# A change to a kernel

A Trainium2 kernel in Tile. Each change is traced through the code before it is run; then its result is given, and at the end why.

## The inputs

The reference program's inputs, by name, type and shape:

~~~text
x: float32 [2, 512, 512]
ctx_512: float32 [2, 1024, 128]
L0_xattn_Wq: float32 [2048, 512]
L0_xattn_w_kc_q: float32 [16, 128, 384]
L0_xattn_w_kc_kv: float32 [16, 128, 128]
L0_xattn_W_qr: float32 [16, 384, 64]
L0_xattn_W_kr: float32 [16, 128, 64]
L0_xattn_Wo: float32 [512, 2048]
L0_ffn_gate_w: float32 [2048, 512]
L0_ffn_gate_b: float32 [2048]
L0_ffn_val_w: float32 [2048, 512]
L0_ffn_val_b: float32 [2048]
L0_ffn_out_w: float32 [512, 2048]
L0_ffn_out_b: float32 [512]
~~~

## The kernel

This version passes the check below. Parts that the changes do not touch are left out, as marked.

~~~python
from contextlib import ExitStack
import numpy as np
import concourse.bacc as bacc
import concourse.bass as bass
import concourse.tile as tile
from concourse import bass_isa, mybir
from concourse._compat import with_exitstack
from concourse.bass_utils import run_bass_kernel_spmd
from concourse.masks import make_identity
F32 = mybir.dt.float32
F32R = mybir.dt.float32r
F16 = mybir.dt.float16
BF16 = mybir.dt.bfloat16
I32 = mybir.dt.int32
AF = mybir.ActivationFunctionType
ALU = mybir.AluOpType
AX = mybir.AxisListType
B, S, L, DIM = 2, 512, 1024, 512
H, K, DC, DCQ, R = 16, 128, 128, 384, 64
HID = 4 * DIM
NT = B * S // 128
P = 128
WA = 4 * K + DCQ
WB = WA + 3 * R
WALL = WB + DC + DIM
MAGIC = 12582912.0
ATT = 2.0 ** 15
NP = 16
WARM = 36
FP = 4 * HID // NP
STEPS = [(2 * p + n, b) for p in range(6) for b in range(B) for n in range(2)]
STEPS += [(12, 0), (13, 0), (12, 1), (14, 0), (15, 0), (15, 1), (14, 1), (13, 1)]
NI = len(STEPS)
SPLITS = list(range(H)) + [13]
SPLIT = [h for h, _ in STEPS[:-1]] + [H]
ISSUE = {
    "accumulate": (
        760, 701, 693, 742, 895, 812, 888, 941, 1101, 1204, 1135, 1086, 1245, 1192, 1327, 1223, 1507, 1458, 1483,
        1536, 1600, 1682, 1718, 1649, 1875, 1884, 1925, 1993, 2022, 2044, 2148, 2129, 2303, 2327, 2389, 2521, 2468,
        2532, 2480, 2608, 2674, 2725, 2688, 2809, 2838, 2963, 3027, 2913, 3040, 3110, 3130, 3180, 3396, 3346, 3436,
        3372, 3253, 3243, 3245, 3228, 3474, 3461, 3463, 3458,
    ),
    "b_hi": (221, 477, 602, 719, 917, 1219, 1350, 1449, 1798, 1974, 2201, 2354, 2578, 2799, 2914, 3124),
    "b_lo": (273, 502, 613, 801, 969, 1290, 1357, 1546, 1802, 1998, 2250, 2375, 2588, 2829, 2979, 3171),
    "c_hi": (
        525, 611, 688, 776, 856, 987, 1043, 1142, 1303, 1368, 1438, 1558, 1668, 1800, 1849, 1990, 2107, 2209, 2285,
        2409, 2536, 2621, 2696, 2803, 2887, 2989, 3075, 3159, 3212, 3292, 3365, 3439,
    ),
    "c_lo": (
        528, 621, 697, 779, 866, 1003, 1053, 1147, 1308, 1375, 1440, 1571, 1670, 1823, 1861, 2004, 2121, 2217, 2291,
        2417, 2549, 2625, 2704, 2804, 2895, 2997, 3084, 3183, 3219, 3300, 3373, 3440,
    ),
    "e_hi": (
        288, 306, 354, 381, 410, 446, 481, 508, 537, 558, 575, 616, 641, 662, 681, 694, 724, 743, 770, 790, 819, 837,
        854, 881, 901, 925, 943, 972, 989, 1011, 1029, 1059, 1080, 1108, 1129, 1149, 1189, 1212, 1240, 1248, 1291,
        1309, 1337, 1356, 1394, 1417, 1446, 1472, 1502, 1527, 1551, 1579, 1596, 1627, 1647, 1675, 1698, 1722, 1754,
        1777, 1790, 1839, 1844, 1895, 1899, 1937, 1945, 1982, 2007, 2035, 2058, 2088, 2106, 2127, 2158, 2191, 2203,
        2229, 2253, 2275, 2302, 2329, 2353, 2371, 2400, 2423, 2451, 2475, 2510, 2539, 2552, 2577, 2611, 2627, 2657,
        2680, 2697, 2732, 2752, 2773, 2805, 2824, 2847, 2875, 2893, 2909, 2949, 2955, 2987, 2996, 3038, 3023, 3083,
        3092, 3122, 3141, 3160, 3174, 3216, 3234, 3264, 3277, 3316, 3318, 3342, 3354, 3376, 3389,
    ),
    "e_lo": (
        296, 319, 359, 382, 423, 465, 486, 519, 539, 573, 577, 623, 645, 666, 684, 703, 744, 745, 774, 798, 827, 839,
        863, 885, 911, 927, 946, 973, 1000, 1019, 1041, 1065, 1087, 1117, 1146, 1162, 1194, 1215, 1250, 1258, 1292,
        1324, 1339, 1374, 1408, 1420, 1451, 1481, 1505, 1534, 1557, 1581, 1616, 1630, 1654, 1688, 1704, 1726, 1759,
        1778, 1795, 1846, 1854, 1897, 1907, 1954, 1958, 1986, 2015, 2036, 2068, 2091, 2111, 2133, 2167, 2194, 2214,
        2238, 2267, 2282, 2317, 2332, 2357, 2379, 2402, 2428, 2455, 2484, 2515, 2541, 2569, 2591, 2618, 2635, 2661,
        2683, 2708, 2733, 2757, 2782, 2810, 2827, 2861, 2885, 2901, 2916, 2952, 2957, 2990, 3000, 3041, 3028, 3088,
        3103, 3126, 3145, 3162, 3185, 3221, 3241, 3271, 3281, 3317, 3321, 3352, 3357, 3386, 3393,
    ),
    "e_turn": (
        309, 366, 403, 414, 453, 497, 518, 523, 545, 599, 607, 638, 648, 683, 707, 729, 766, 771, 791, 813, 831, 857,
        892, 898, 926, 959, 962, 992, 1006, 1046, 1068, 1092, 1095, 1137, 1167, 1179, 1202, 1226, 1267, 1281, 1306,
        1330, 1363, 1385, 1444, 1456, 1465, 1512, 1523, 1548, 1565, 1612, 1629, 1644, 1678, 1711, 1721, 1751, 1766,
        1810, 1814, 1859, 1888, 1909, 1927, 1959, 1972, 2014, 2024, 2063, 2104, 2126, 2152, 2159, 2176, 2215, 2237,
        2256, 2273, 2311, 2351, 2359, 2387, 2401, 2432, 2467, 2476, 2504, 2523, 2568, 2598, 2605, 2649, 2651, 2666,
        2717, 2735, 2768, 2783, 2802, 2812, 2836, 2870, 2888, 2917, 2931, 2967, 2978, 2999, 3020, 3073, 3079, 3101,
        3127, 3144, 3166, 3195, 3201, 3231, 3260, 3286, 3289, 3332, 3334, 3359, 3371, 3404, 3407,
    ),
    "ff_end": (3673, 3641, 3766, 3719, 3813, 3812, 3816, 3821),
    "ff_gate": (
        3401, 3408, 3424, 3417, 3455, 3482, 3485, 3457, 3525, 3539, 3503, 3497, 3562, 3577, 3548, 3582, 3604, 3625,
        3634, 3611, 3668, 3674, 3652, 3642, 3693, 3725, 3688, 3715, 3754, 3767, 3772, 3745,
    ),
    "ff_hint": (
        3462, 3501, 3490, 3472, 3554, 3570, 3559, 3567, 3608, 3635, 3628, 3614, 3643, 3646, 3665, 3660, 3697, 3722,
        3703, 3709, 3741, 3768, 3747, 3753, 3770, 3782, 3788, 3778, 3801, 3804, 3803, 3802,
    ),
    "ff_hmax": (
        3418, 3435, 3445, 3438, 3469, 3498, 3505, 3489, 3563, 3568, 3593, 3585, 3596, 3620, 3617, 3623, 3645, 3658,
        3654, 3657, 3692, 3696, 3702, 3704, 3729, 3748, 3731, 3749, 3779, 3787, 3791, 3784,
    ),
    "ff_hround": (
# ... lines 94 to 341 left out
        2124, 2221, 2258, 2324, 2356, 2421, 2449, 2505, 2522, 2636, 2653, 2715, 2754, 2831, 2841, 2925, 2956, 3003,
        3016, 3097, 3102, 3224, 3238, 3305, 3322,
    ),
    "t_lo": (
        219, 317, 404, 501, 606, 734, 795, 919, 983, 1120, 1171, 1273, 1418, 1521, 1624, 1728, 1843, 1934, 2040, 2149,
        2246, 2347, 2438, 2528, 2645, 2747, 2858, 2947, 3022, 3119, 3229, 3312,
    ),
    "t_res": (
        210, 297, 397, 495, 594, 723, 786, 909, 963, 1089, 1165, 1261, 1386, 1501, 1617, 1715, 1829, 1928, 2029, 2135,
        2226, 2342, 2425, 2520, 2643, 2744, 2849, 2941, 3009, 3109, 3227, 3308,
    ),
    "val_all": (107,),
    "val_max": (85, 91),
    "val_part": (110, 114, 137, 142, 249, 255, 115, 125),
    "val_scale": (108,),
    "val_turn": (63, 130, 235, 101),
    "w_all": (1036, 1597, 2456),
    "w_clip": (
        1058, 1098, 1169, 1213, 1262, 1298, 1346, 1401, 1429, 1489, 1526, 1568, 1614, 1663, 1707, 1749, 1791, 1838,
        1879, 1913, 1979, 2023, 2081, 2134, 2182, 2223, 2262, 2316, 2339, 2395, 2441, 2489, 2527, 2566, 2600, 2641,
        2684, 2740, 2789, 2840, 2975, 3065, 3179, 3256, 3303, 3381, 3426, 3470,
    ),
    "w_gamma": (1045, 1733, 2502),
    "w_hi": (48, 106, 329, 445, 690, 802, 1096, 1210, 1485, 1634, 1976, 2084, 2334, 2501, 2663, 2792, 3060),
    "w_lo": (52, 116, 365, 468, 758, 811, 1112, 1246, 1547, 1672, 1996, 2123, 2398, 2525, 2711, 2801, 3112),
    "w_out": (415, 546, 661, 899, 1014, 1322, 1442, 1758, 1949, 2151, 2299, 2561, 2761, 2867, 3049, 3182),
    "w_round": (
        1055, 1097, 1163, 1206, 1254, 1293, 1336, 1387, 1423, 1484, 1522, 1563, 1601, 1651, 1706, 1738, 1768, 1820,
        1868, 1911, 1965, 2010, 2076, 2132, 2179, 2219, 2254, 2296, 2336, 2393, 2439, 2481, 2519, 2562, 2595, 2633,
        2679, 2727, 2777, 2828, 2966, 3029, 3170, 3237, 3294, 3378, 3422, 3466,
    ),
    "w_store": (
        1075, 1158, 1188, 1236, 1283, 1329, 1369, 1436, 1460, 1519, 1544, 1591, 1643, 1685, 1734, 1781, 1815, 1858,
        1905, 1939, 2006, 2061, 2115, 2160, 2202, 2244, 2304, 2326, 2374, 2433, 2471, 2513, 2560, 2596, 2644, 2665,
        2734, 2770, 2811, 2879, 3111, 3142, 3209, 3279, 3336, 3403, 3480, 3499,
    ),
    "w_sum": (
        305, 435, 494, 557, 636, 668, 704, 732, 780, 818, 842, 855, 897, 935, 1015, 1031, 1077, 1103, 1128, 1153,
        1203, 1228, 1269, 1310, 1344, 1371, 1406, 1445, 1474, 1500, 1524, 1549, 1582, 1608, 1650, 1674, 1691, 1724,
        1767, 1803, 1855, 1900, 1946, 1991, 2034, 2116, 2190, 2307,
    ),
    "w_tern": (
        1063, 1124, 1174, 1224, 1270, 1312, 1355, 1407, 1452, 1504, 1531, 1575, 1623, 1671, 1717, 1752, 1794, 1845,
        1892, 1933, 1995, 2037, 2086, 2137, 2188, 2234, 2263, 2318, 2368, 2415, 2454, 2500, 2534, 2567, 2606, 2660,
        2710, 2755, 2797, 2869, 2980, 3135, 3198, 3272, 3320, 3388, 3437, 3493,
    ),
    "w_total": (1034, 1566, 2320),
    "wk_hi": (12, 20),
    "wk_lo": (22, 24),
    "wo_hi": (430, 553, 667, 900, 1024, 1331, 1450, 1762, 1957, 2162, 2306, 2564, 2767, 2881, 3056, 3186),
    "wo_lo": (436, 562, 676, 905, 1027, 1376, 1469, 1774, 1964, 2173, 2319, 2584, 2791, 2890, 3066, 3214),
    "wr_hi": (43, 178, 393, 493, 748, 871, 1177, 1280, 1584, 1804, 2009, 2128, 2413, 2554, 2709, 2868, 3167),
    "wr_lo": (56, 196, 394, 579, 751, 923, 1180, 1300, 1586, 1809, 2013, 2138, 2446, 2565, 2721, 2912, 3172),
}
def sb(t):
    return t.bitcast(F32)
def keep_order(tc, instructions):
    last = {}
    for i in instructions:
        if i.engine in last:
            tc.add_manual_dep(
                i,
                last[i.engine].name,
                mybir.DependencyInfo(mybir.DependencyClass.NoSync, mybir.DependencyReason.DATA),
                reason="issue order",
            )
        last[i.engine] = i
@with_exitstack
def cross_attention_ffn(ctx: ExitStack, tc, x, ctxt, wall, wkr, tq, tk, fw, fbias, out):
    nc = tc.nc
    pool = lambda name, bufs, **kw: ctx.enter_context(tc.tile_pool(name=name, bufs=bufs, **kw))
    psc = pool("psc", 2, space=bass.MemoryType.PSUM)
    psb = pool("psb", 4, space=bass.MemoryType.PSUM)
    dram = pool("dram", 1, space=bass.MemoryType.DRAM)
    const = pool("const", 1)
    small = pool("small", 4)
    wspl, wop, kst, etp, cst, t1p, ep = (
        pool(n, b) for n, b in (("wspl", 2), ("wop", 4), ("kst", 2), ("etp", 3), ("cst", 4), ("t1p", 2), ("ep", 2))
    )
    late = {}
    def bank(name):
        return psb.tile([P, 512], F32, tag="bank", name=name)
    ident = const.tile([P, P], F32, name="ident")
    make_identity(nc, ident)
    warm = psc.tile([P, L], F32, tag="sc", name="warm")
    for n in range(WARM):
        nc.tensor.matmul(warm[:, 0:P], lhsT=ident, rhs=ident, start=True, stop=True)
    magic = const.tile([P, 2], F32, name="magic")
    nc.gpsimd.memset(magic[:, 0:1], MAGIC)
    nc.gpsimd.memset(magic[:, 1:2], -MAGIC)
    x1 = const.tile([P, NT, DIM], F32, name="x1")
    kvh = const.tile([P, B, L // P, DC], F16, name="kvh")
    kvl = const.tile([P, B, L // P, DC], F16, name="kvl")
    inv = const.tile([P, 1], F32, name="inv")
    fg = const.tile([P, 3], F32, name="fg")
    mv = const.tile([P, NT, 2], F32, name="mv")
    kd = [dram.tile([P, 2, B * L], F32, name=f"kd{p}") for p in range(H // 2)]
    fd = [dram.tile([P, 4 * HID], BF16, name=f"fd{n}") for n in range(3)]
    cosq = const.tile([P, 3, S], F32, tag="cosq", name="cosq")
    sinq = const.tile([P, 3, S], F32, tag="sinq", name="sinq")
    hidh = [const.tile([P, 4, S], F32R, tag=f"hidh{b}", name=f"hidh{b}") for b in range(B)]
    hidl = [const.tile([P, 4, S], F32R, tag=f"hidl{b}", name=f"hidl{b}") for b in range(B)]
    plan = []
    issue = {name: iter(places) for name, places in ISSUE.items()}
    def at(fn, *args):
        plan.append((next(issue[fn.__name__]), fn, args))
    raw, wsp, wbs, wos, keys = {}, {}, {}, {}, {}
    qs, up, cs, us, hs, ls, rs, ts, sc, sm, es, ets, mx, cc, pj = ({} for _ in range(15))
    fs, ft, fo, fsum, fgw = {}, {}, {}, {}, {}
    def load_a(u):
        raw[u, 0] = const.tile([P, WB], F32, tag="rawa", name=f"rawa{u}")
        nc.sync.dma_start(raw[u, 0], wall[SPLITS[u], :, 0:WB])
    def load_b(h):
        raw[h, 1] = const.tile([P, WALL - WB], F32, tag="rawb", name=f"rawb{h}")
        nc.sync.dma_start(raw[h, 1], wall[h, :, WB:])
    def key_direct(i, q):
        if q == 0:
            keys[i] = kst.tile([P, L], F32R, tag="ks", name=f"ks{i}")
        r = i * 64
        for n in range(2):
            nc.sync.dma_start(sb(keys[i][n * 64:n * 64 + 64, block(q)]), sb(k2[0, q][n][r:r + 64, :]))
    def load_keys(i):
        h, b = STEPS[i]
        r = (h % 2) * 64
        cols = slice(b * L, (b + 1) * L)
        k = keys[i] = kst.tile([P, L], F32R, tag="ks", name=f"ks{i}")
        nc.sync.dma_start(sb(k[0:64, :]), kd[h // 2][r:r + 64, 0, cols])
        nc.sync.dma_start(sb(k[64:128, :]), kd[h // 2][r:r + 64, 1, cols])
    def w_hi(u):
        w = [wspl.tile([P, WA], F32R, tag=t, name=f"{t}{u}") for t in ("whi", "wlo")]
        wsp[u] = w
        nc.gpsimd.tensor_scalar(w[0], raw[u, 0][:, 0:WA], 1.0, 0.0, ALU.mult, ALU.add)
    def w_lo(u):
        nc.gpsimd.tensor_tensor(wsp[u][1], raw[u, 0][:, 0:WA], sb(wsp[u][0]), ALU.subtract)
    def wr_raw(u):
        return raw[u, 0][:, WA:WB].rearrange("p (c r) -> p c r", c=3)
    def wr_hi(u):
        wsp[u, 2] = wspl.tile([P, 3, 2 * R], F32R, tag="wr", name=f"wr{u}")
        nc.scalar.copy(wsp[u, 2][:, :, 0:R], wr_raw(u))
    def wr_lo(u):
        w = wsp[u, 2]
        nc.gpsimd.tensor_tensor(w[:, :, R:2 * R], wr_raw(u), sb(w[:, :, 0:R]), ALU.subtract)
    def b_hi(h):
        wbs[h] = [const.tile([P, DC + DIM], F32R, tag=t, name=f"{t}{h}") for t in ("bh", "bl")]
        nc.scalar.copy(wbs[h][0], raw[h, 1])
    def b_lo(h):
        nc.gpsimd.tensor_tensor(wbs[h][1], raw.pop((h, 1)), sb(wbs[h][0]), ALU.subtract)
    def w_out(h):
        bh, bl = wbs.pop(h)
        ps = bank(f"wops{h}")
        for n, (a, c) in enumerate(((bh, bh), (bh, bl), (bl, bh))):
            nc.tensor.matmul(ps, lhsT=a[:, 0:DC], rhs=c[:, DC:], start=n == 0, stop=n == 2)
        wos[h] = [ps]
    def wo_hi(h):
        wos[h] += [wop.tile([P, DIM], F32R, tag=t, name=f"{t}{h}") for t in ("woh", "wol")]
        nc.scalar.activation(wos[h][1], wos[h][0], AF.Copy, scale=inv)
    def wo_lo(h):
        ps, hi, lo = wos[h]
        nc.vector.scalar_tensor_tensor(lo, ps, inv, sb(hi), ALU.mult, ALU.subtract)
    def q_down(i, c):
        h, b = STEPS[i]
        whi, wlo = wsp[SPLIT[i]]
        if c == 0:
            qs[i] = [bank(f"qps{i}")]
        for n, (a, m) in enumerate(((whi, hidh), (whi, hidl), (wlo, hidh))):
            nc.tensor.matmul(
                qs[i][0], lhsT=a[:, c * K:(c + 1) * K], rhs=m[b][:, c, :],
                start=c == 0 and n == 0, stop=c == 3 and n == 2,
            )
    def q_hi(i):
        qs[i].append(late["qk"].tile([P, S], F32R, tag="qh", name=f"qh{i}"))
        nc.scalar.copy(qs[i][1], qs[i][0])
    def q_lo(i):
        qs[i].append(late["qk"].tile([P, S], F32R, tag="ql", name=f"ql{i}"))
        nc.vector.tensor_tensor(qs[i][2], qs[i][0], sb(qs[i][1]), ALU.subtract)
    def q_up(i, j):
        whi, wlo = wsp[SPLIT[i]]
        _, qh, ql = qs[i]
        ps = up[i, j] = bank(f"ups{i}_{j}")
        wc = slice(4 * K + j * P, 4 * K + (j + 1) * P)
        for n, (a, m) in enumerate(((whi, qh), (whi, ql), (wlo, qh))):
            nc.tensor.matmul(ps, lhsT=a[:, wc], rhs=m, start=n == 0, stop=n == 2)
    def rot_copy(i, j):
        cs[i, 1 - j] = late["cp"].tile([P, S], F32, tag="c", name=f"c{i}_{j}")
        nc.scalar.copy(cs[i, 1 - j], up[i, j])
    def rot_half(i, half):
        if (i, 2) not in cs:
            cs[i, 2] = late["cp"].tile([P, S], F32, tag="c", name=f"c{i}_2")
        d, s = (slice(0, 64), slice(64, 128)) if half == 0 else (slice(64, 128), slice(0, 64))
        nc.scalar.copy(cs[i, 2][d, :], up[i, 2][s, :])
    def rot_cos(i, j):
        us[i, j] = late["up"].tile([P, S], F32, tag="u", name=f"u{i}_{j}")
        nc.vector.tensor_tensor(us[i, j], up[i, j], cosq[:, j, :], ALU.mult)
    def rot_sin(i, j):
        nc.gpsimd.tensor_tensor(cs[i, j], cs[i, j], sinq[:, j, :], ALU.mult)
    def rot_add(i, j):
        nc.gpsimd.tensor_tensor(us[i, j], us[i, j], cs.pop((i, j)), ALU.add)
    def rot_hi(i, j):
        hs[i, j] = late["hp"].tile([P, S], F32R, tag="h", name=f"h{i}_{j}")
        nc.scalar.copy(hs[i, j], us[i, j])
    def rot_lo(i, j):
        ls[i, j] = late["lp"].tile([P, S], F32R, tag="l", name=f"l{i}_{j}")
        nc.gpsimd.tensor_tensor(ls[i, j], us.pop((i, j)), sb(hs[i, j]), ALU.subtract)
    def q_rank(i, n):
        j = (1, 0, 2)[n]
        if n == 0:
            rs[i] = bank(f"rps{i}")
        for m, t in enumerate((hs.pop((i, j)), ls.pop((i, j)))):
            nc.tensor.matmul(rs[i], lhsT=wsp[SPLIT[i], 2][:, j, :], rhs=t, start=n == 0 and m == 0, stop=n == 2 and m == 1)
    def t_hi(i, half):
        if i not in ts:
            ts[i] = [t1p.tile([P, S], F32R, tag=t, name=f"{t}_{i}") for t in ("t1", "t2")]
        nc.scalar.copy(ts[i][0][half * 64:half * 64 + 64, :], rs[i][0:64, :])
    def t_res(i):
        t1, t2 = ts[i]
        nc.vector.tensor_tensor(t2[64:128, :], rs[i][0:64, :], sb(t1[0:64, :]), ALU.subtract)
    def t_lo(i):
        t2 = ts[i][1]
        nc.vector.tensor_tensor(t2[0:64, :], sb(t2[64:128, :]), rs[i][64:128, :], ALU.add)
    def score(i, st):
        t1, t2 = ts[i]
        rows = slice(st * P, (st + 1) * P)
        ps = sc[i, st] = psc.tile([P, L], F32, tag="sc", name=f"sc{i}_{st}")
        for n, (a, p) in enumerate(((t1, P), (t2, 64))):
            for c in range(2):
                cols = slice(c * 512, (c + 1) * 512)
                nc.tensor.matmul(ps[:, cols], lhsT=a[0:p, rows], rhs=keys[i][0:p, cols], start=n == 0, stop=n == 1)
    def s_max(i, st):
        m = sm[i, st] = small.tile([P, 3], F32, tag="m", name=f"m{i}_{st}")
        nc.vector.tensor_reduce(m[:, 0:1], sc[i, st], AX.X, ALU.max, negate=True)
    def s_exp(i, st):
        m, ps = sm[i, st], sc[i, st]
        nc.scalar.activation(ps, ps, AF.Exp, bias=m[:, 0:1], accum_out=m[:, 1:2])
    def s_scale(i, st):
        m = sm[i, st]
        nc.vector.tensor_scalar(m[:, 2:3], m[:, 1:2], 1.0 / ATT, None, ALU.mult)
    def s_recip(i, st):
        m = sm[i, st]
        nc.vector.reciprocal(m[:, 2:3], m[:, 2:3])
    def e_hi(i, st):
        e = es[i, st] = ep.tile([P, 2, L], F16, tag="e", name=f"e{i}_{st}")
        nc.scalar.activation(e[:, 0, :], sc[i, st], AF.Copy, scale=sm[i, st][:, 2:3])
    def e_lo(i, st):
        e = es[i, st]
        m = sm.pop((i, st))
        nc.vector.scalar_tensor_tensor(e[:, 1, :], sc.pop((i, st)), m[:, 2:3], e[:, 0, :], ALU.mult, ALU.subtract)
    def e_turn(i, st):
        if st % 2 == 0:
            ets[i, st // 2] = etp.tile([P, 16, 2 * P], F16, tag="et", name=f"et{i}_{st}")
        half = slice((st % 2) * P, (st % 2) * P + P)
        nc.sync.dma_start_transpose(ets[i, st // 2][:, :, half], es.pop((i, st)).rearrange("p a l -> p (a l)"))
    def mix(i, q):
        b, half = STEPS[i][1], q // 4
        if q == 0:
            mx[i] = bank(f"mps{i}")
        ps, et = mx[i][:, half * 256:(half + 1) * 256], ets[i, half]
        for c in (q % 4 * 2, q % 4 * 2 + 1):
            for n, (a, m) in enumerate(((kvh, 0), (kvh, 8), (kvl, 0))):
                nc.tensor.matmul(ps, lhsT=a[:, b, c, :], rhs=et[:, m + c, :], start=c == 0 and n == 0, stop=c == 7 and n == 2)
    def c_hi(i):
        cc[STEPS[i]] = [cst.tile([P, S], F32R, tag=t, name=f"{t}{i}") for t in ("ch", "cl")]
        nc.scalar.copy(cc[STEPS[i]][0], mx[i])
    def c_lo(i):
        ch, cl = cc[STEPS[i]]
        nc.vector.tensor_tensor(cl, mx.pop(i), sb(ch), ALU.subtract)
    def project(pair, b, st):
        ps = pj[pair, b, st] = bank(f"pps{pair}_{b}_{st}")
        rows = slice(st * P, (st + 1) * P)
        m = 0
        for h in [x for x, y in STEPS if y == b][2 * pair:2 * pair + 2]:
            ch, cl = cc[h, b]
            _, woh, wol = wos[h]
            for a, w in ((ch, woh), (ch, wol), (cl, woh)):
                nc.tensor.matmul(ps, lhsT=a[:, rows], rhs=w, start=m == 0, stop=m == 5)
                m += 1
    def accumulate(pair, b, st):
        t = b * 4 + st
        nc.vector.tensor_tensor(x1[:, t, :], pj.pop((pair, b, st)), x1[:, t, :], ALU.add)
    def load_sum(f):
        fs[f] = const.tile([P, FP], F32, tag="fs", name=f"fs{f}")
        nc.sync.dma_start(fs[f], fw[f // NP][:, f % NP * FP:(f % NP + 1) * FP])
    def w_sum(f):
        w, p = f // NP, f % NP
        if p == 0:
            fsum[w] = small.tile([P, NP], F32, tag="fsum", name=f"fsum{w}", bufs=1)
        nc.scalar.activation(fs[f], fs[f], AF.Abs, accum_out=fsum[w][:, p:p + 1])
        fs.pop(f)
    def w_total(w):
        fgw[w] = small.tile([P, 4], F32, tag="fgw", name=f"fgw{w}", bufs=2)
        nc.vector.tensor_reduce(fgw[w][:, 0:1], fsum[w], AX.X, ALU.add)
    def w_all(w):
        nc.gpsimd.partition_all_reduce(fgw[w][:, 1:2], fgw[w][:, 0:1], P, bass_isa.ReduceOp.add)
    def w_gamma(w):
        g = fgw[w]
        nc.vector.tensor_scalar(g[:, 2:3], g[:, 1:2], 1.0 / (4 * HID * P), 1e-5, ALU.mult, ALU.max)
        nc.vector.reciprocal(g[:, 3:4], g[:, 2:3])
        nc.vector.tensor_scalar(fg[:, w:w + 1], g[:, 2:3], 1.0 / 127.0, None, ALU.mult)
    def load_tern(f):
        ft[f] = const.tile([P, FP], F32, tag="ft", name=f"ft{f}")
        nc.sync.dma_start(ft[f], fw[f // NP][:, f % NP * FP:(f % NP + 1) * FP])
    def w_round(f):
        nc.gpsimd.tensor_scalar(ft[f], ft[f], fgw[f // NP][:, 3:4], MAGIC, ALU.mult, ALU.add)
    def w_clip(f):
        nc.vector.tensor_scalar(ft[f], ft[f], MAGIC - 1.0, MAGIC + 1.0, ALU.max, ALU.min)
    def w_tern(f):
        fo[f] = const.tile([P, FP], BF16, tag="fo", name=f"fo{f}")
        nc.gpsimd.tensor_scalar(fo[f], ft.pop(f), 1.0, -MAGIC, ALU.mult, ALU.add)
    def w_store(f):
        nc.sync.dma_start(fd[f // NP][:, f % NP * FP:(f % NP + 1) * FP], fo.pop(f))
    rln, nms = {}, {}
    def scratch(t, n):
        return const.tile([P, DIM], F32, tag="ft" if n == 1 else "fs", name=f"junk{n}_{t}")
    def ln_stats(t):
        st = small.tile([P, 6], F32, name=f"bn{t}", tag="bn")
        nc.vector.bn_stats(st, x1[:, t, :])
        nc.vector.bn_aggr(mv[:, t, :], st)
    def ln_sum(t, n):
        nc.scalar.activation(scratch(t, n), x1[:, t, :], AF.Copy, accum_out=mv[:, t, 1:2])
    def ln_mean(b, n):
        m = slice(b * 4, b * 4 + 4)
        nms[b, n] = small.tile([P, 4], F32, name=f"nm{n}_{b}", tag="nm", bufs=2)
        nc.vector.tensor_scalar(mv[:, m, 0], mv[:, m, 1], 1.0 / DIM, None, ALU.mult)
        nc.vector.tensor_scalar(nms[b, n], mv[:, m, 1], -1.0 / DIM, None, ALU.mult)
    def ln_square(t, n):
        nc.scalar.activation(
            scratch(t, n), x1[:, t, :], AF.Square, bias=nms[t // 4, n][:, t % 4:t % 4 + 1], accum_out=mv[:, t, 1:2]
        )
    def ln_eps(b, n):
        rln[b, n] = [small.tile([P, 4], F32, name=f"{s}{n}_{b}", tag=s, bufs=2) for s in ("lnv", "lns", "lny", "lnt", "lnb")]
        scale = 1.0 if (b, n) == (0, 1) else 1.0 / DIM
        nc.vector.tensor_scalar(rln[b, n][0], mv[:, b * 4:b * 4 + 4, 1], scale, 1e-5, ALU.mult, ALU.add)
    def ln_sqrt(b, n):
        nc.scalar.activation(rln[b, n][1], rln[b, n][0], AF.Sqrt)
    def ln_rstd(b, n):
        v, s, y, t, nb = rln[b, n]
        nc.vector.reciprocal(y, s)
        nc.vector.tensor_tensor(t, y, y, ALU.mult)
        nc.vector.tensor_tensor(t, t, v, ALU.mult)
        nc.vector.tensor_scalar(t, t, -0.5, 1.5, ALU.mult, ALU.add)
        nc.vector.tensor_tensor(y, y, t, ALU.mult)
        nc.vector.scalar_tensor_tensor(nb, mv[:, b * 4:b * 4 + 4, 0], -1.0, y, ALU.mult, ALU.mult)
    def ln_apply(dst, t, n):
        c = slice(t % 4, t % 4 + 1)
        r, nb = rln[t // 4, n][2][:, c], rln[t // 4, n][4][:, c]
        if n == 2 or t % 2:
            nc.scalar.activation(dst, x1[:, t, :], AF.Identity, bias=nb, scale=r)
        else:
            nc.vector.tensor_scalar(dst, x1[:, t, :], mv[:, t, 0:1], r, ALU.subtract, ALU.mult)
    hid, hps = {}, {}
    def load_x(t):
        nc.sync.dma_start(x1[:, t, :], x[t * P:(t + 1) * P, :])
    def hid_norm(t):
        hid[t] = t1p.tile([P, DIM], F32, tag="t2", name=f"hid{t}")
        ln_apply(hid[t], t, 1)
    def hid_turn(t):
        hps[t] = bank(f"hidps{t}")
        for c in range(4):
            nc.tensor.transpose(hps[t][:, c * P:(c + 1) * P], hid[t][:, c * P:(c + 1) * P], ident)
    def hid_part(t, lo):
        pv = hps[t].rearrange("p (c s) -> p c s", c=4)
        b, cols = t // 4, slice(t % 4 * P, (t % 4 + 1) * P)
        if lo:
            nc.vector.tensor_tensor(hidl[b][:, :, cols], pv, sb(hidh[b][:, :, cols]), ALU.subtract)
        else:
            nc.scalar.copy(hidh[b][:, :, cols], pv)
    setup = ExitStack()
    s1 = setup.enter_context(tc.tile_pool(name="set", bufs=1))
    ca = s1.tile([P, B * L], F32, name="ca")
    cw = s1.tile([P, B * L], F32, name="cw")
    ck = s1.tile([P, 2, L], F32, name="ck")
    wk = kst.tile([P, H * R], F32, tag="ks", name="wk")
    kvt = [ep.tile([P, L], F32, tag="e", name=f"kvt{b}") for b in range(B)]
    khi, klo = ([wop.tile([P, 512], F32R, tag=t, name=f"{t[2]}k{q}") for q in range(4)] for t in ("woh", "wol"))
    wkp = etp.tile([P, 2, H * R], F32R, tag="et", name="wkp")
    kps, k2 = {}, {}
    def block(q):
        return slice(q * 512, (q + 1) * 512)
    def load_table(j):
        nc.sync.dma_start(ck[:, :, block(j)], tk[:, :, block(j)])
    def load_ctx(q):
        nc.sync.dma_start(ca[:, block(q)], ctxt[:, block(q)])
    def load_swapped(q):
        nc.sync.dma_start(cw[0:64, block(q)], ctxt[64:128, block(q)])
        nc.sync.dma_start(cw[64:128, block(q)], ctxt[0:64, block(q)])
    def kv_sin(q):
        nc.gpsimd.tensor_tensor(cw[:, block(q)], cw[:, block(q)], ck[:, 1, block(q % 2)], ALU.mult)
    def kv_cos(q):
        nc.vector.tensor_tensor(kvt[q // 2][:, block(q % 2)], ca[:, block(q)], ck[:, 0, block(q % 2)], ALU.mult)
    def kv_add(q):
        t = kvt[q // 2][:, block(q % 2)]
        (nc.gpsimd if q % 2 else nc.vector).tensor_tensor(t, t, cw[:, block(q)], ALU.add)
    def kv_hi(q):
        nc.scalar.copy(khi[q], kvt[q // 2][:, block(q % 2)])
    def kv_lo(q):
        nc.vector.tensor_tensor(klo[q], kvt[q // 2][:, block(q % 2)], sb(khi[q]), ALU.subtract)
    def load_wk():
        nc.sync.dma_start(wk, wkr)
    def load_cos():
        nc.sync.dma_start(cosq, tq[:, 0])
    def load_sin():
        nc.sync.dma_start(sinq, tq[:, 1])
    wkc = (slice(0, 256), slice(256, H * R))
    def wk_hi(j):
        nc.scalar.copy(wkp[:, 0, wkc[j]], wk[:, wkc[j]])
    def wk_lo(j):
        nc.gpsimd.tensor_tensor(wkp[:, 1, wkc[j]], wk[:, wkc[j]], sb(wkp[:, 0, wkc[j]]), ALU.subtract)
    def key_make(p, q):
        kps[p, q] = bank(f"kps{p}_{q}")
        for n, (a, c) in enumerate(((0, khi), (0, klo), (1, khi))):
            nc.tensor.matmul(kps[p, q], lhsT=wkp[:, a, p * P:(p + 1) * P], rhs=c[q], start=n == 0, stop=n == 2)
    def key_hi(p, q):
        k2[p, q] = [cst.tile([P, 512], F32R, tag="ch", name=f"kh{p}_{q}")]
        nc.scalar.copy(k2[p, q][0], kps[p, q])
    def key_lo(p, q):
        k2[p, q].append(cst.tile([P, 512], F32R, tag="cl", name=f"kl{p}_{q}"))
        nc.vector.tensor_tensor(k2[p, q][1], kps[p, q], sb(k2[p, q][0]), ALU.subtract)
    def key_store(p, q):
        for n in range(2):
            nc.sync.dma_start(kd[p][:, n, block(q)], sb(k2[p, q][n]))
    am = small.tile([P, 8], F32, name="am", bufs=1)
    vps = {}
    def val_max(b):
        nc.vector.tensor_reduce(am[:, b:b + 1], kvt[b], AX.X, ALU.max, apply_absolute_value=True)
    def val_all():
        nc.gpsimd.partition_all_reduce(am[:, 2:4], am[:, 0:2], P, bass_isa.ReduceOp.max)
    def val_scale():
        nc.vector.scalar_tensor_tensor(am[:, 4:5], am[:, 2:3], 1e-30, am[:, 3:4], ALU.max, ALU.max)
        nc.vector.tensor_scalar(am[:, 5:6].bitcast(I32), am[:, 4:5].bitcast(I32), 0x7F800000, None, ALU.bitwise_and)
        nc.vector.tensor_scalar(am[:, 6:7], am[:, 5:6], 2.0 ** -14, None, ALU.mult)
        nc.vector.reciprocal(am[:, 7:8], am[:, 6:7])
        nc.vector.tensor_scalar(inv, am[:, 6:7], 1.0 / ATT, None, ALU.mult)
    def val_turn(q):
        vps[q] = bank(f"vps{q}")
        for c in range(4):
            o = q % 2 * 512 + c * P
            nc.tensor.transpose(vps[q][:, c * P:(c + 1) * P], kvt[q // 2][:, o:o + P], ident)
    def val_part(q, lo):
        dst = slice((q % 2) * 4, (q % 2) * 4 + 4)
        pv = vps[q].rearrange("p (c d) -> p c d", c=4)
        hi = kvh[:, q // 2, dst, :]
        if lo:
            nc.vector.scalar_tensor_tensor(kvl[:, q // 2, dst, :], pv, am[:, 7:8], hi, ALU.mult, ALU.subtract)
        else:
            nc.scalar.activation(hi, pv, AF.Copy, scale=am[:, 7:8])
    def more_space():
        setup.close()
        for n, b in (("qk", 1), ("cp", 2), ("up", 2), ("hp", 3), ("lp", 3)):
            late[n] = pool(n, b)
    fy, fq, fqt, fam, fsc, gps, gs, vs, hd, ha, hq, ht, ops = ({} for _ in range(13))
    wg, wv, wo, bias = [], [], [], {}
    def load_ff(n):
        tags = ("hidh0", "hidl0") if n == 0 else ("hidh1", "hidl1")
        for c, tag in enumerate(tags):
            t = const.tile([P, 2, HID], BF16, tag=tag, name=f"ffw{n}{c}")
            nc.sync.dma_start(t, fd[n][:, c * 2 * HID:(c + 1) * 2 * HID].rearrange("p (c f) -> p c f", c=2))
            (wg, wv)[n].append(t)
    def load_ff_out(c):
        t = etp.tile([P, 8, DIM], BF16, tag="et", name=f"ffo{c}")
        nc.sync.dma_start(t, fd[2][:, c * 8 * DIM:(c + 1) * 8 * DIM].rearrange("p (c f) -> p c f", c=8))
        wo.append(t)
    def load_bias():
        for n, tag in enumerate(("cosq", "sinq")):
            t = const.tile([P, 3, 512], F32, tag=tag, name=f"bias{n}")
            nc.sync.dma_start(t.rearrange("p c f -> p (c f)"), fbias[:, n * HID:n * HID + 1536].to_broadcast((P, 1536)))
            for j in range(3):
                bias[n, j] = t[:, j, :]
        t = const.tile([P, 2, 512], F32, tag="rawa", name="bias2")
        for n in range(2):
            nc.sync.dma_start(t[:, n, :], fbias[:, n * HID + 1536:(n + 1) * HID].to_broadcast((P, 512)))
            bias[n, 3] = t[:, n, :]
        bias[2] = const.tile([P, DIM], F32, tag="rawb", name="bias3")
        nc.sync.dma_start(bias[2], fbias[:, 2 * HID:].to_broadcast((P, DIM)))
    def ff_norm(t):
        n, tag = ("hp", "h") if t % 2 else ("lp", "l")
        fy[t] = late[n].tile([P, DIM], F32, tag=tag, name=f"fy{t}")
        ln_apply(fy[t], t, 2)
    def ff_max(t):
        b = t // 4
        if b not in fam:
            fam[b] = small.tile([P, 4], F32, tag="fam", name=f"fam{b}", bufs=2)
        nc.vector.tensor_reduce(fam[b][:, t % 4:t % 4 + 1], fy[t], AX.X, ALU.max, apply_absolute_value=True)
    def ff_scales(b):
        fsc[b] = small.tile([P, 3, 4], F32, tag="fsc", name=f"fsc{b}", bufs=2)
        nc.vector.tensor_scalar(fam[b], fam[b], 1e-5, None, ALU.max)
        nc.vector.reciprocal(fsc[b][:, 2, :], fam[b])
        for n in range(2):
            nc.vector.tensor_scalar(fsc[b][:, n, :], fam[b], fg[:, n:n + 1], None, ALU.mult)
        nc.vector.tensor_scalar(fsc[b][:, 2, :], fsc[b][:, 2, :], 127.0, None, ALU.mult)
    def ff_round(t):
        nc.scalar.activation(fy[t], fy[t], AF.Identity, bias=magic[:, 0:1], scale=fsc[t // 4][:, 2, t % 4:t % 4 + 1])
    def ff_int(t):
        n, tag = ("hp", "h") if t % 2 else ("lp", "l")
        fq[t] = late[n].tile([P, DIM], BF16, tag=tag, name=f"fq{t}")
        nc.gpsimd.tensor_scalar(fq[t], fy.pop(t), 1.0, -MAGIC, ALU.mult, ALU.add)
    def ff_turn(t):
        if t % 2 == 0:
            fqt[t] = late["qk"].tile([P, 2, 4, P], BF16, tag="qh" if t % 4 else "ql", name=f"fqt{t}")
            fqt[t + 1] = fqt[t][:, 1]
            fqt[t] = fqt[t][:, 0]
        nc.sync.dma_start_transpose(fqt[t], fq.pop(t))
    def ff_residual(t):
        nc.gpsimd.tensor_tensor(x1[:, t, :], x1[:, t, :], bias[2], ALU.add)
    def ff_in(t, j, n):
        if n == 0:
            gps[t, j] = psc.tile([P, L], F32, tag="sc", name=f"gv{t}_{j}")
        w = (wg, wv)[n]
        for c in range(4):
            nc.tensor.matmul(
                gps[t, j][:, n * 512:(n + 1) * 512], lhsT=fqt[t][:, c, :], rhs=w[c // 2][:, c % 2, block(j)],
                start=c == 0, stop=c == 3,
            )
    def ff_gate(t, j):
        gs[t, j] = late["cp"].tile([P, 512], F32, tag="c", name=f"g{t}_{j}")
        s = fsc[t // 4][:, 0, t % 4:t % 4 + 1]
        nc.vector.scalar_tensor_tensor(gs[t, j], gps[t, j][:, 0:512], s, bias[0, j], ALU.mult, ALU.add)
    def ff_silu(t, j):
        nc.scalar.activation(gs[t, j], gs[t, j], AF.Silu)
    def ff_value(t, j):
        vs[t, j] = late["up"].tile([P, 512], F32, tag="u", name=f"v{t}_{j}")
        s = fsc[t // 4][:, 1, t % 4:t % 4 + 1]
        nc.vector.scalar_tensor_tensor(vs[t, j], gps[t, j][:, 512:1024], s, bias[1, j], ALU.mult, ALU.add)
    def ff_prod(t, j):
        hd[t, j] = cst.tile([P, 512], F32, tag="ch" if j % 2 else "cl", name=f"hd{t}_{j}")
        e = nc.vector if (t, j) == (NT - 1, 3) else nc.gpsimd
        e.tensor_tensor(hd[t, j], gs.pop((t, j)), vs.pop((t, j)), ALU.mult)
    def ff_hmax(t, j):
        if t not in ha:
            ha[t] = small.tile([P, 8], F32, tag="ha", name=f"ha{t}", bufs=4)
        nc.vector.tensor_reduce(ha[t][:, j:j + 1], hd[t, j], AX.X, ALU.max, apply_absolute_value=True)
    def ff_hscale(t):
        a = ha[t]
        nc.vector.tensor_reduce(a[:, 4:5], a[:, 0:4], AX.X, ALU.max)
        nc.vector.tensor_scalar(a[:, 5:6], a[:, 4:5], 1e-5, None, ALU.max)
        nc.vector.reciprocal(a[:, 6:7], a[:, 5:6])
        nc.vector.tensor_scalar(a[:, 7:8], a[:, 5:6], fg[:, 2:3], None, ALU.mult)
        nc.vector.tensor_scalar(a[:, 6:7], a[:, 6:7], 127.0, None, ALU.mult)
    def ff_hround(t, j):
        if t == NT - 1 and j < 2:
            nc.vector.tensor_scalar(hd[t, j], hd[t, j], ha[t][:, 6:7], MAGIC, ALU.mult, ALU.add)
        else:
            nc.scalar.activation(hd[t, j], hd[t, j], AF.Identity, bias=magic[:, 0:1], scale=ha[t][:, 6:7])
    def turns(t):
        return 2 if t == NT - 1 else 1
    def ff_hint(t, j):
        if t not in hq:
            hq[t] = kst.tile([P, HID], BF16, tag="ks", name=f"hq{t}")
        h = hd.pop((t, j))
        if j < 2:
            e = nc.vector if t == NT - 1 else nc.gpsimd
            e.tensor_scalar(hq[t][:, block(j)], h, 1.0, -MAGIC, ALU.mult, ALU.add)
        else:
            nc.scalar.activation(hq[t][:, block(j)], h, AF.Identity, bias=magic[:, 1:2])
    def ff_hturn(t, n):
        if n == 0:
            ht[t] = ep.tile([P, 16, P], BF16, tag="e", name=f"ht{t}")
        c = 16 // turns(t)
        nc.sync.dma_start_transpose(ht[t][:, n * c:(n + 1) * c, :], hq[t][:, n * c * P:(n + 1) * c * P])
    def ff_out(t, n):
        if n == 0:
            ops[t] = bank(f"fops{t}")
        for c in range(n * 4, n * 4 + 4):
            nc.tensor.matmul(ops[t], lhsT=ht[t][:, c, :], rhs=wo[c // 8][:, c % 8, :], start=c == 0, stop=c == 15)
    def ff_end(t):
        fy[t] = t1p.tile([P, DIM], F32, tag="t1", name=f"of{t}")
        nc.vector.scalar_tensor_tensor(fy[t], ops[t], ha[t][:, 7:8], x1[:, t, :], ALU.mult, ALU.add)
    def ff_store(t):
        nc.sync.dma_start(out[t * P:(t + 1) * P, :], fy.pop(t))
    for t in range(NT):
        at(load_x, t)
# ... lines 911 to 990 left out
def _table(length, dim):
    e = np.arange(0, dim, 2, dtype=np.float32) / np.float32(dim)
    inv = np.float32(1.0) / np.power(10000.0, e.astype(np.float64)).astype(np.float32)
    f = (np.arange(length, dtype=np.float32)[:, None] * inv[None, :]).astype(np.float32).astype(np.float64)
    sgn = np.where(np.arange(dim) < dim // 2, -1.0, 1.0)[:, None]
    cos = np.repeat(np.cos(f), 2, axis=-1).T
    sin = np.repeat(np.sin(f), 2, axis=-1).T * sgn
    return cos.astype(np.float32), sin.astype(np.float32)
def kernel(**inp):
# ... lines 1000 to 1012 left out
    fw = [
        a[n].T.reshape(-1, P, a[n].shape[0]).transpose(1, 0, 2).reshape(P, 4 * HID)
        for n in ("L0_ffn_gate_w", "L0_ffn_val_w", "L0_ffn_out_w")
    ]
    fbias = np.concatenate([a["L0_ffn_gate_b"], a["L0_ffn_val_b"], a["L0_ffn_out_b"]])[None, :]
    arrays = {"x": x, "ctxt": ctxt, "wall": wall, "wkr": wkr, "tq": tq, "tk": tk, "fg": fw[0], "fv": fw[1], "fo": fw[2], "fb": fbias}
    arrays = {k: np.ascontiguousarray(v) for k, v in arrays.items()}
    nc = bacc.Bacc("TRN2", target_bir_lowering=False, num_devices=1)
    d = {k: nc.dram_tensor(f"in_{k}", v.shape, mybir.dt.from_np(v.dtype), kind="ExternalInput").ap() for k, v in arrays.items()}
    out = nc.dram_tensor("out", (B * S, DIM), F32, kind="ExternalOutput").ap()
# ... lines 1023 to 1027 left out
~~~

## The check

Each version is built for the chip and then run in the instruction-level simulator with its race detector on. The run must end, and the outputs must be finite and agree with the reference within bounds. A version can fail by a data race, a semaphore race, a deadlock, NaN or inf, wrong values, a read of memory that it has not written, or a refusal by the build. The simulator fills memory that was never written with NaN and refuses most reads of bytes that still belong to an earlier tile. Tile gives a tile its slot at its first write; tiles of one tag take their slots in the order in which the code first writes them, while other ready work may be reordered; a deadlock over slots is found when the kernel is built.

## Change 1, to the kernel above

~~~diff
--- before.py
+++ after.py
@@ -3,7 +3,7 @@
 import concourse.bacc as bacc
 import concourse.bass as bass
 import concourse.tile as tile
-from concourse import bass_isa, mybir
+from concourse import mybir
 from concourse._compat import with_exitstack
 from concourse.bass_utils import run_bass_kernel_spmd
 from concourse.masks import make_identity
@@ -426,9 +426,10 @@
     warm = psc.tile([P, L], F32, tag="sc", name="warm")
     for n in range(WARM):
         nc.tensor.matmul(warm[:, 0:P], lhsT=ident, rhs=ident, start=True, stop=True)
-    magic = const.tile([P, 2], F32, name="magic")
+    magic = const.tile([P, 3], F32, name="magic")
     nc.gpsimd.memset(magic[:, 0:1], MAGIC)
     nc.gpsimd.memset(magic[:, 1:2], -MAGIC)
+    nc.gpsimd.memset(magic[:, 2:3], 1.0)
     x1 = const.tile([P, NT, DIM], F32, name="x1")
     kvh = const.tile([P, B, L // P, DC], F16, name="kvh")
     kvl = const.tile([P, B, L // P, DC], F16, name="kvl")
@@ -630,10 +631,11 @@
         fgw[w] = small.tile([P, 4], F32, tag="fgw", name=f"fgw{w}", bufs=2)
         nc.vector.tensor_reduce(fgw[w][:, 0:1], fsum[w], AX.X, ALU.add)
     def w_all(w):
-        nc.gpsimd.partition_all_reduce(fgw[w][:, 1:2], fgw[w][:, 0:1], P, bass_isa.ReduceOp.add)
+        fgw[w, 1] = bank(f"wgp{w}")
+        nc.tensor.matmul(fgw[w, 1][:, 0:1], lhsT=fgw[w][:, 0:1].to_broadcast((P, P)), rhs=magic[:, 2:3], start=True, stop=True)
     def w_gamma(w):
         g = fgw[w]
-        nc.vector.tensor_scalar(g[:, 2:3], g[:, 1:2], 1.0 / (4 * HID * P), 1e-5, ALU.mult, ALU.max)
+        nc.vector.tensor_scalar(g[:, 2:3], fgw.pop((w, 1))[:, 0:1], 1.0 / (4 * HID * P), 1e-5, ALU.mult, ALU.max)
         nc.vector.reciprocal(g[:, 3:4], g[:, 2:3])
         nc.vector.tensor_scalar(fg[:, w:w + 1], g[:, 2:3], 1.0 / 127.0, None, ALU.mult)
     def load_tern(f):
@@ -763,10 +765,16 @@
     def val_max(b):
         nc.vector.tensor_reduce(am[:, b:b + 1], kvt[b], AX.X, ALU.max, apply_absolute_value=True)
     def val_all():
-        nc.gpsimd.partition_all_reduce(am[:, 2:4], am[:, 0:2], P, bass_isa.ReduceOp.max)
+        amp = psc.tile([P, L], F32, tag="sc", name="amp")
+        nc.vector.memset(am[:, 3:4], 0.0)
+        nc.vector.tensor_tensor(am[:, 2:3], am[:, 0:1], am[:, 1:2], ALU.max)
+        nc.tensor.transpose(amp[0:1, 0:P], am[:, 2:3], ident)
+        nc.vector.tensor_reduce(am[0:1, 4:5], amp[0:1, 0:P], AX.X, ALU.max)
+        nc.vector.tensor_scalar(am[0:1, 4:5], am[0:1, 4:5], 1e-30, None, ALU.max)
+        nc.vector.tensor_scalar(am[0:1, 3:4].bitcast(I32), am[0:1, 4:5].bitcast(I32), 0x7F800000, None, ALU.bitwise_and)
+        nc.tensor.matmul(amp[:, P:P + 1], lhsT=am[:, 3:4].to_broadcast((P, P)), rhs=ident[:, 0:1], start=True, stop=True)
+        nc.vector.tensor_copy(am[:, 5:6], amp[:, P:P + 1])
     def val_scale():
-        nc.vector.scalar_tensor_tensor(am[:, 4:5], am[:, 2:3], 1e-30, am[:, 3:4], ALU.max, ALU.max)
-        nc.vector.tensor_scalar(am[:, 5:6].bitcast(I32), am[:, 4:5].bitcast(I32), 0x7F800000, None, ALU.bitwise_and)
         nc.vector.tensor_scalar(am[:, 6:7], am[:, 5:6], 2.0 ** -14, None, ALU.mult)
         nc.vector.reciprocal(am[:, 7:8], am[:, 6:7])
         nc.vector.tensor_scalar(inv, am[:, 6:7], 1.0 / ATT, None, ALU.mult)
~~~

### Trace

1. The diff, in order.
 - The import drops `bass_isa`.
 - `magic` grows from [P, 2] to [P, 3] (4 bytes per partition more), with a GpSimd memset of column 2 to 1.0.
 - `w_all(w)` drops the GpSimd reduce, opens `bank(f"wgp{w}")` in `psb` (tag "bank", 4 slots), and issues a matmul into column 0.
 - `w_gamma(w)` reads that PSUM column through `fgw.pop((w, 1))`.
 - `val_all` drops the GpSimd reduce, opens `amp` in `psc` (tag "sc", 2 slots), and runs five Vector operations, a transpose, a matmul and a copy.
 - `val_scale` loses its first two lines and starts from `am[:, 5:6]`.

2. Import and constant. The two removed calls were the printed uses of `bass_isa.ReduceOp`; the kernel is partly left out, so hidden uses cannot be excluded. `magic[:, 2:3]` is an SBUF memset on GpSimd, legal there, and is written before any planned function runs. The users of columns 0 and 1 keep their indices. This closes.

3. Arithmetic of `w_all`. `lhsT` is `fgw[w][:, 0:1]` repeated along the free dimension, [128, 128] with step 0, fp32. `rhs` is `magic[:, 2:3]`, [128, 1]. The Trainium skill, in "TensorE: Matmul & The Clock Gate", gives `lhsT.T @ rhs`, so out[m, 0] = sum over k of s[k] × 1.0, the same total on all 128 partitions. That is what the all-reduce returned. Both operands are fp32 SBUF and the output is one fp32 column of one bank. Dim 0 still steps one row and the zero step is in a later dimension. Summation order may differ by rounding, which scales gamma by a few last bits and at most flips weights lying at a rounding edge.

4. Names and readers. For w = 1: `w_sum` has 16 pieces per matrix, the last of w = 1 at place 1549; `w_total` is at 1566 and creates `fgw[1]`; `w_all` at 1597 writes key (1, 1); `w_gamma` at 1733 pops it. For w = 0 the places are 1031, 1034, 1036, 1045; for w = 2 they are 2307, 2320, 2456, 2502. Each writer precedes its reader. `w_gamma` has one PSUM tensor input and writes SBUF on Vector. `w_round` still reads `fgw[w][:, 3:4]`, written in `w_gamma`; its first places are 1055, 1738 and 2519. This closes. Column 1 of `fgw[w]` is now neither written nor read.

5. Does the reduction in `val_all` see only written bytes? `val_max` fills `am[:, 0]` and `am[:, 1]` at 85 and 91; `val_all` is at 107. The memset writes column 3 on all partitions; the max writes column 2 on all partitions. `transpose(amp[0:1, 0:P], am[:, 2:3], ident)` takes [128, 1] to [1, 128]. The reduce reads exactly `amp[0:1, 0:128]`. Column 4 is written and read at partition 0 only. The AND replaces column 3 at partition 0 only, leaving zeros on 1 to 127. The matmul reads all of column 3, so nothing unwritten enters the sum.

6. Value. out[m] = sum over k of am[k, 3] × ident[k, 0]. Only k = 0 has ident 1, giving am[0, 3]; the rest are 0 × 0. The value is a power of two, because 0x7F800000 keeps only the exponent. Flooring by 1e-30 happens before the mask, as earlier. `am[:, 5:6]` therefore gets the previous number on every partition, and `val_scale` continues unchanged. `am[:, 7:8]` stays finite.

7. Bank state inside `amp`. Transpose columns 0 to 127 and matmul column 128 share the first bank. The matmul has `start=True`, which clears the bits of its bank and overwrites; the data in columns 0 to 127 has already been consumed, since the matmul's operand depends on the reduce. Does the Vector read collide with the PE write? The "PSUM — Partial Sum Buffer" page of the Trainium skill makes simultaneous use of one bank and quadrant an error, but here the chain max, transpose, reduce, AND, matmul, copy is a true dependency chain that Tile orders with semaphores. No race follows.

8. Slots of "sc". `warm` is written by 36 matmuls before planned work; `amp` is second of two slots. Its last reader is the Vector copy inside `val_all`. The first `t_res` is at 210 and `score` needs its result, so the score tiles come later. They can reuse both slots. PSUM totals 2 × 2 + 4 × 1 = 8 banks, unchanged.

9. Moved queues at 107. PE now stands behind `val_max` there, and Vector stands behind PE twice. The inputs `kvt` come from loads, Vector and GpSimd additions, none needing a later PE instruction. No cycle arises.

10. Slots of "bank". Question: can `wgp{w}` starve the four slots? For w = 0 it is held from 1036 to 1045. For w = 2 it runs from 2456 to 2502. For w = 1 it runs from 1597 to 1733, over accumulates at 1600, 1649, 1682, 1718, `t_lo` at 1624 and 1728, and `c_lo` at 1670. During that span one slot is lost, leaving three for `mps`, `rps`, `qps`, `ups` and `pps`.

11. Testing that span. `mps12` is fed by e_turn places 1523, 1548, 1565 and 1612 and ends at 1670. `mps13` follows turns 1629, 1644, 1678 and 1711 and ends at 1800. So a mix bank is held for most of the span. `rps` is freed at 1624. A short tile (`ups`, `qps`, `pps`) must use what remains, one or two slots. Here a cycle needs a PE first write whose slot is freed only by Vector or Scalar work that itself needs later PE work or is queued behind something needing it. The places of `q_down`, `q_up`, `q_rank`, `mix` and `project`, and the planner itself, are in the left-out lines, so neither a cycle nor its absence is shown. This stays open as the main risk.

12. Is `w_gamma` itself blocked for a local reason? Its input at 1597 needs only the Vector reduce at 1566, fed by Scalar sums through 1549. The added matmul is not part of a later chain, so only the lost slot matters. The GpSimd queue loses work and gains no waits.

13. Weighing. Values, written bytes, engine legality and bank ordering close. The riskiest new access is `wgp1` held from 1597 to 1733 in the four-slot "bank" tag. If it fails, a build-time slot deadlock would come first. The printed releases show the other holders turning over within the span, and no printed line forms a cycle. The forecast is a pass with substantial doubt on that slot.

Verdict before the run: it passes the check (chance of passing: 60 in 100).

### Result

The version passed the check. It also gave the right result on a Trainium2 chip.

## Why change 1 passed

A near version deadlocked:

~~~text
DeadlockException: Deadlock detected!
Tile amp_403 (needed by I-406, InstMatmult from kernel.py::771) is waiting for a slot of tag 'bank' of pool 'psb' (bufs=4); all of that tag's slots are held by ups0_0_391, ups0_1_396, vps0_299, vps3_385.
If the tiles on a line above must be live at the same time, raise bufs= for their tag or give some of them another tag.
  line 1031, in kernel: with tile.TileContext(nc) as tc:
~~~

From that version to this one:

~~~diff
--- before.py
+++ after.py
@@ -766,5 +766,5 @@
         nc.vector.tensor_reduce(am[:, b:b + 1], kvt[b], AX.X, ALU.max, apply_absolute_value=True)
     def val_all():
-        amp = bank("amp")
+        amp = psc.tile([P, L], F32, tag="sc", name="amp")
         nc.vector.memset(am[:, 3:4], 0.0)
         nc.vector.tensor_tensor(am[:, 2:3], am[:, 0:1], am[:, 1:2], ALU.max)
~~~

`val_all` needs PSUM at a point where the open `vps` bank tiles cannot be released. `vps0` and `vps3` are first written at 63 and 101, taking the `val_turn` places in q order. Their readers are in `val_part`, which scales by `am[:, 7:8]`. That column comes from `val_scale` at 108, after `val_all` at 107.

The near version wrote `amp = bank("amp")`. Its message names four holders of tag 'bank': `ups0_0_391`, `ups0_1_396`, `vps0_299` and `vps3_385`. The two `vps` tiles wait, through `val_part`, for the result that `amp` must produce. The two `ups` tiles were likely stuck because a reader such as `rot_cos` is queued on Vector behind the reduce that waits for `amp`; the message does not say so.

`amp = psc.tile([P, L], F32, tag="sc", name="amp")` avoids that tag. "sc" has two slots. `warm` takes one and has no printed reader, and `score` needs `t_res`, whose first place is 210.

The deciding rule, from the code and the message, is that a tile needed to free the holders of all of a tag's slots cannot wait for a slot of that tag. The value survives because `am[:, 3:4]` is zeroed before the matmul sums it against `ident[:, 0:1]`.

The trace in hindsight. Step 8 decided it for `amp`, but did not ask why "bank" would fail there. Steps 9 and 11 never tied `vps0` and `vps3` to `val_part`.

Step 4 is false: "its first places are 1055, 1738 and 2519". Sixteen pieces per matrix make the second 1768; 1738 is the sixteenth piece of the first matrix.

Step 11 is false: mps13 "ends at 1800". That is `c_hi`; the last reader, `c_lo`, is at 1823.

Step 12 is false: "The added matmul is not part of a later chain". Its result goes through `w_gamma` into `fgw[w][:, 3:4]`, which `w_round` reads, as step 4 says.

Steps 10 and 11 left open whether `wgp1`, held from 1597 to 1733, starves the "bank" tag. The result settles that no slot deadlock occurs there. Step 11 rested on left-out PE places, and step 4's numbering on left-out calls in index order.

To carry over. When a reduction moves from GpSimd to TensorE and gains a PSUM tile, list which tiles of its tag are already held and whether their readers need the reduction's result or are queued behind work that waits for it; if they do, check that the new tile's tag has a slot free of them.
